# A change to a kernel

A Trainium2 kernel in Tile for eight cores. Each change is traced through the code before it is run; then its result is given, and at the end why.

## The reference

~~~python
import numpy as np
import jax
import jax.numpy as jnp
def _softmax(x, axis=-1):
    return jax.nn.softmax(x, axis=axis)
def _gelu(x):
    return jax.nn.gelu(x, approximate=True)
def _silu(x):
    return jax.nn.silu(x)
def _sigmoid(x):
    return jax.nn.sigmoid(x)
def _layernorm(x, axis=-1, eps=1e-05):
    m = jnp.mean(x, axis=axis, keepdims=True)
    v = jnp.var(x, axis=axis, keepdims=True)
    return (x - m) / jnp.sqrt(v + eps)
def _scatter_add(tgt, idx, src, axis=0):
    return tgt.at[idx].add(src)
def _segment_sum(src, seg, n):
    return jax.ops.segment_sum(src, seg, n)
kernel_name = 'mk_adaln_ffn_d1_seqx_r8_a5725b'
def setup_float32(seed: int=0):
    np.random.seed(seed)
    _w = jnp.asarray
    def _rec_inputs():
        import jax
        import jax.numpy as jnp
        _rk = jax.random.key(0)
        x = -0.000125 + 0.9999 * jax.random.normal(jax.random.fold_in(_rk, 1), (32, 128, 128), jnp.float32)
        _lenS = 128 - jax.random.randint(jax.random.fold_in(_rk, 7), (32,), 0, max(1, 128 // 4) + 1, jnp.int32)
        _lenS2 = 128 - jax.random.randint(jax.random.fold_in(_rk, 8), (32,), 0, max(1, 128 // 4) + 1, jnp.int32)
        cond_1024 = -0.00493535 + 1.00056 * jax.random.normal(jax.random.fold_in(_rk, 11), (32, 128), jnp.float32)
        return (x, cond_1024)
    x, cond_1024 = _rec_inputs()
    def _L0_cond_setup():
        import jax, jax.numpy as jnp
        import numpy as np
        import math
        N, T, D, H = (64, 64, 128, 128)
        key = jax.random.key(0)
        k1, k2, k3, k4 = jax.random.split(key, 4)
        x = jax.random.normal(k1, (N, T, D), dtype=jnp.float32)
        h0 = jax.random.normal(k2, (N, H), dtype=jnp.float32)
        Wx = jax.random.normal(k3, (D, 4 * H), dtype=jnp.float32) / math.sqrt(D)
        Wh = jax.random.normal(k4, (H, 4 * H), dtype=jnp.float32) / math.sqrt(H)
        b = jnp.zeros((4 * H,), dtype=jnp.float32)
        return {'x': x, 'h0': h0, 'Wx': Wx, 'Wh': Wh, 'b': b}
    _L0_cond_all = _L0_cond_setup()
    _L0_cond_in = {k: v for k, v in _L0_cond_all.items() if k in ('Wx', 'Wh', 'b')}
    del _L0_cond_all
    def _L0_ffn_setup():
        import jax, jax.numpy as jnp
        import numpy as np
        D, H, O, E, TOPK = (128, 512, 128, 8, 2)
        B, S = (4, 128)
        key = jax.random.key(0)
        ks = jax.random.split(key, 12)
        std = 0.02
        return {'hidden_states': jax.random.normal(ks[0], (B, S, D), dtype=jnp.float32), 'norm_weight': jnp.ones((D,), dtype=jnp.float32), 'router_w': jax.random.normal(ks[1], (E, D), dtype=jnp.float32) * std, 'sw1': jax.random.normal(ks[2], (D, H), dtype=jnp.float32) * (1.0 / np.sqrt(D)), 'sb1': jnp.zeros((H,), dtype=jnp.float32), 'sw2': jax.random.normal(ks[3], (H, O), dtype=jnp.float32) * (1.0 / np.sqrt(H)), 'sb2': jnp.zeros((O,), dtype=jnp.float32), 'ew1': jax.random.normal(ks[4], (E, D, H), dtype=jnp.float32) * (1.0 / np.sqrt(D)), 'eb1': jnp.zeros((E, H), dtype=jnp.float32), 'ew2': jax.random.normal(ks[5], (E, H, O), dtype=jnp.float32) * (1.0 / np.sqrt(H)), 'eb2': jnp.zeros((E, O), dtype=jnp.float32)}
    _L0_ffn_all = _L0_ffn_setup()
    _L0_ffn_in = {k: v for k, v in _L0_ffn_all.items() if k in ('norm_weight', 'router_w', 'sw1', 'sb1', 'sw2', 'sb2', 'ew1', 'eb1', 'ew2', 'eb2')}
    del _L0_ffn_all
    return {'x': x, 'cond_1024': cond_1024, 'L0_cond_Wx': _L0_cond_in['Wx'], 'L0_cond_Wh': _L0_cond_in['Wh'], 'L0_cond_b': _L0_cond_in['b'], 'L0_ffn_norm_weight': _L0_ffn_in['norm_weight'], 'L0_ffn_router_w': _L0_ffn_in['router_w'], 'L0_ffn_sw1': _L0_ffn_in['sw1'], 'L0_ffn_sb1': _L0_ffn_in['sb1'], 'L0_ffn_sw2': _L0_ffn_in['sw2'], 'L0_ffn_sb2': _L0_ffn_in['sb2'], 'L0_ffn_ew1': _L0_ffn_in['ew1'], 'L0_ffn_eb1': _L0_ffn_in['eb1'], 'L0_ffn_ew2': _L0_ffn_in['ew2'], 'L0_ffn_eb2': _L0_ffn_in['eb2']}
def reference_float32(x, cond_1024, L0_cond_Wx, L0_cond_Wh, L0_cond_b, L0_ffn_norm_weight, L0_ffn_router_w, L0_ffn_sw1, L0_ffn_sb1, L0_ffn_sw2, L0_ffn_sb2, L0_ffn_ew1, L0_ffn_eb1, L0_ffn_ew2, L0_ffn_eb2):
    import jax
    import jax.numpy as jnp
    def _L0_cond_ref(x, h0, Wx, Wh, b):
        import jax, jax.numpy as jnp
        import numpy as np
        import math
        N, T, D, H = (64, 64, 128, 128)
        Hdim = h0.shape[1]
        c0 = jnp.zeros_like(h0)
        xW = jnp.einsum('ntd,dk->tnk', x, Wx) + b
        def step(carry, xw_t):
            prev_h, prev_c = carry
            a = xw_t + prev_h @ Wh
            i = jax.nn.sigmoid(a[:, :Hdim])
            f = jax.nn.sigmoid(a[:, Hdim:2 * Hdim])
            o = jax.nn.sigmoid(a[:, 2 * Hdim:3 * Hdim])
            g = jnp.tanh(a[:, 3 * Hdim:])
            next_c = f * prev_c + i * g
            next_h = o * jnp.tanh(next_c)
            return ((next_h, next_c), next_h)
        _, hs = jax.lax.scan(step, (h0, c0), xW)
        return jnp.transpose(hs, (1, 0, 2))
    def _L0_ffn_ref(hidden_states, norm_weight, router_w, sw1, sb1, sw2, sb2, ew1, eb1, ew2, eb2):
        import jax, jax.numpy as jnp
        import numpy as np
        D, H, O, E, TOPK = (128, 512, 128, 8, 2)
        B, S = (4, 128)
        b, s, d = hidden_states.shape
        var = jnp.mean(jnp.square(hidden_states), axis=-1, keepdims=True)
        normed = hidden_states * jax.lax.rsqrt(var + 1e-08) * norm_weight
        shared = jnp.maximum(normed @ sw1 + sb1, 0.0) @ sw2 + sb2
        flat = normed.reshape(-1, d)
        T = flat.shape[0]
        probs = jax.nn.sigmoid(flat @ router_w.T)
        scores, idx = jax.lax.top_k(probs, TOPK)
        w = scores / (jnp.sum(scores, axis=-1, keepdims=True) + 1e-06)
        comb = jnp.zeros((T, E), dtype=flat.dtype)
        comb = comb.at[jnp.arange(T)[:, None], idx].add(w)
        h = jnp.maximum(jnp.einsum('td,edh->teh', flat, ew1) + eb1[None, :, :], 0.0)
        eo = jnp.einsum('teh,eho->teo', h, ew2) + eb2[None, :, :]
        routed = jnp.einsum('teo,te->to', eo, comb)
        return shared + routed.reshape(b, s, -1)
    x = x + _L0_ffn_ref(_L0_cond_ref(x, cond_1024, L0_cond_Wx, L0_cond_Wh, L0_cond_b), L0_ffn_norm_weight, L0_ffn_router_w, L0_ffn_sw1, L0_ffn_sb1, L0_ffn_sw2, L0_ffn_sb2, L0_ffn_ew1, L0_ffn_eb1, L0_ffn_ew2, L0_ffn_eb2)
    return x
_drawn_inputs = setup_float32
def setup_float32(seed=0):
    import zlib
    import numpy as np
    out = dict(_drawn_inputs(seed))
    spreads = {'L0_cond_b': (0.0, 0.1),
     'L0_ffn_norm_weight': (1.0, 0.2),
     'L0_ffn_sb1': (0.0, 0.1),
     'L0_ffn_sb2': (0.0, 0.1),
     'L0_ffn_eb1': (0.0, 0.1),
     'L0_ffn_eb2': (0.0, 0.1)}
    factors = {}
    for name, (base, spread) in spreads.items():
        noise = np.random.default_rng([zlib.crc32(name.encode()), seed]).standard_normal(out[name].shape)
        drawn = base * np.exp(spread * noise) if base else spread * noise
        out[name] = jnp.asarray(drawn.astype(out[name].dtype))
    for name, factor in factors.items():
        out[name] = (out[name] * factor).astype(out[name].dtype)
    return out
def setup_inputs():
    return {k: jnp.asarray(v).astype(jnp.bfloat16) for k, v in setup_float32(0).items()}
def reference(**inputs):
    out = reference_float32(**{k: v.astype(jnp.float32) for k, v in inputs.items()})
    return jax.tree.map(lambda v: v.astype(jnp.bfloat16), out)
~~~

## The kernel

This version passes the check below.

~~~python
import numpy as np
import ml_dtypes
import concourse.bass as bass
from concourse import mybir
from concourse.kernels.custom_comms.mesh import tile_mesh_allgather_device
ACT = mybir.ActivationFunctionType
ALU = mybir.AluOpType
F32, BF16, F16, I32 = mybir.dt.float32, mybir.dt.bfloat16, mybir.dt.float16, mybir.dt.int32
B, T = 4, 128
W, L, S = 24, 4, 26
GROUPS = [(0, 9), (9, 9), (18, 8)]
N = W + L
TP = W + L * S
TOL = 2.0 ** -8
E, H, D, C = 8, 512, 128, 4
def input_shard_spec():
    cores = ("core_a", "core_b", "hbm")
    return {"x": (cores, None, None), "cond_1024": (cores, None)}
def kernel(tc, ins, outs):
    nc = tc.nc
    x, out = ins["x"], outs[0]
    pe, act, dve, pool, sp = nc.tensor, nc.scalar, nc.vector, nc.gpsimd, nc.sync
    with tc.sbuf_pool(name="const", bufs=1) as cp, \
            tc.sbuf_pool(name="work", bufs=3) as wp, \
            tc.sbuf_pool(name="h1p", bufs=3) as hp:
        act.preload_act_table_set("sigmoid_and_others")
        xN = cp.tile([128, B, D], BF16, name="xN")
        sp.dma_start(out=xN[:], in_=x[:, :, :].rearrange("b t d -> t b d"))
        ident_d = nc.inline_tensor(np.eye(128, dtype=ml_dtypes.bfloat16), name="ident")
        ident = cp.tile([128, 128], BF16, name="identity")
        sp.dma_start(out=ident[:], in_=ident_d[:, :])
        wx = cp.tile([128, 512], BF16, name="wx")
        act.dma_start(out=wx[:], in_=ins["L0_cond_Wx"][:, :])
        wh = cp.tile([128, 512], BF16, name="wh")
        act.dma_start(out=wh[:], in_=ins["L0_cond_Wh"][:, :])
        RM = max(n for _, n in GROUPS) * B
        KB = 512 // (4 * RM)
        selv = np.zeros((4, 4, KB * RM), np.float32)
        selv[0, 0] = 0.5
        selv[1, 1] = 0.5
        selv[2, 3] = 0.5
        selv[3, 2] = 1.0
        sel_d = nc.inline_tensor(selv.reshape(4, -1).astype(ml_dtypes.bfloat16), name="sel")
        sel = cp.tile([128, 4, KB, RM], BF16, name="sel_t")
        brow = cp.tile([128, 128], BF16, name="brow")
        pool.memset(sel[:], 0.0)
        pool.memset(brow[:], 0.0)
        sp.dma_start(out=sel[0:4].rearrange("p g k r -> p (g k r)"), in_=sel_d[:, :])
        sp.dma_start(out=brow[0:4, :], in_=ins["L0_cond_b"][:].rearrange("(g d) -> g d", g=4))
        cond = cp.tile([B, D], BF16, name="cond")
        act.dma_start(out=cond[:], in_=ins["cond_1024"][:, :])
        w1 = cp.tile([128, E + 1, H], BF16, name="w1")
        sp.dma_start(out=w1[:, 0:E, :], in_=ins["L0_ffn_ew1"][:, :, :].rearrange("e d h -> d e h"))
        sp.dma_start(out=w1[:, E, :], in_=ins["L0_ffn_sw1"][:, :])
        w2 = cp.tile([128, E + 1, C, D], BF16, name="w2")
        sp.dma_start(out=w2[:, 0:E], in_=ins["L0_ffn_ew2"][:, :, :].rearrange("e (p c) o -> p e c o", c=C))
        sp.dma_start(out=w2[:, E], in_=ins["L0_ffn_sw2"][:, :].rearrange("(p c) o -> p c o", c=C))
        b1b = cp.tile([128, E + 1, C], BF16, name="b1b")
        sp.dma_start(out=b1b[:, 0:E], in_=ins["L0_ffn_eb1"][:, :].rearrange("e (p c) -> p e c", c=C))
        sp.dma_start(out=b1b[:, E], in_=ins["L0_ffn_sb1"][:].rearrange("(p c) -> p c", c=C))
        b2 = cp.tile([E + 1, D], BF16, name="b2")
        sp.dma_start(out=b2[0:E, :], in_=ins["L0_ffn_eb2"][:, :])
        sp.dma_start(out=b2[E:E + 1, :], in_=ins["L0_ffn_sb2"][:].rearrange("(a o) -> a o", a=1))
        rw = cp.tile([E, D], BF16, name="rw")
        sp.dma_start(out=rw[:], in_=ins["L0_ffn_router_w"][:, :])
        nwb = cp.tile([128, 1], BF16, name="nwb")
        sp.dma_start(out=nwb[:], in_=ins["L0_ffn_norm_weight"][:].rearrange("(p a) -> p a", a=1))
        wxs = cp.tile([128, 512], BF16, name="wxs")
        dve.tensor_scalar(wxs[:, 0:384], wx[:, 0:384], 0.5, None, ALU.mult)
        dve.tensor_copy(wxs[:, 384:512], wx[:, 384:512])
        whs = cp.tile([128, 512], BF16, name="whs")
        dve.tensor_scalar(whs[:, 0:384], wh[:, 0:384], 0.25, None, ALU.mult)
        dve.tensor_scalar(whs[:, 384:512], wh[:, 384:512], 0.5, None, ALU.mult)
        gcol = [slice(0, 128), slice(128, 256), slice(384, 512), slice(256, 384)]
        xT = cp.tile([128, B, TP], BF16, name="xT")
        if TP > T:
            pool.memset(xT[:, :, T:TP], 0.0)
        hnat, hsave, csave, cfin = [], [], [], []
        for g, (s0, n) in enumerate(GROUPS):
            hnat.append(cp.tile([128, B, L * (n - 1) + N], F16, name=f"hnat{g}"))
            hsave.append(cp.tile([128, B, n], F16, name=f"hsave{g}"))
            csave.append(cp.tile([128, B, n], F32, name=f"csave{g}"))
        def cell(bank4, hrhs, c_in, out_h, tag, R, shape):
            for g in range(4):
                pe.matmul(bank4(g, g + 1), whs[:, gcol[g]], hrhs, start=False, stop=True, skip_group_check=True)
            nst = wp.tile([128, 4, R], F32, name=f"st{tag}")
            act.activation(c_in[:, 0:3, :], bank4(0, 3), ACT.Tanh)
            og = wp.tile([128, R], F32, name=f"og{tag}")
            act.activation(og[:], bank4(3, 4), ACT.Tanh)
            pr = wp.tile([128, 2, R], F32, name=f"pr{tag}")
            dve.scalar_tensor_tensor(pr[:], c_in[:, 0:2, :], 1.0, c_in[:, 2:4, :], ALU.add, ALU.mult)
            dve.scalar_tensor_tensor(nst[:, 3, :], pr[:, 1, :], 0.5, pr[:, 0, :], ALU.mult, ALU.add)
            tcell = wp.tile([128, R], F32, name=f"tc{tag}")
            act.activation(tcell[:], nst[:, 3, :], ACT.Tanh, scale=0.5)
            dve.scalar_tensor_tensor(out_h, shape(og[:]), 1.0, shape(tcell[:]), ALU.add, ALU.mult)
            return nst
        with tc.psum_pool(name="px", bufs=1) as px, tc.psum_pool(name="pg", bufs=2) as pg:
            xps = px.tile([128, B, T], BF16, name="xps", tag="m")
            for b in range(B):
                pe.transpose(xps[:, b, :], xN[:, b, :], ident[:])
            dve.tensor_copy(xT[:, :, 0:T], xps[:])
            cps = px.tile([128, B], BF16, name="cps", tag="m")
            pe.transpose(cps[:], cond[:], ident[0:B, 0:B])
            h0 = cp.tile([128, B], F16, name="h0")
            dve.tensor_scalar(h0[:], cps[:], 2.0, None, ALU.mult)
            rps = px.tile([128, E], BF16, name="rps", tag="m")
            pe.transpose(rps[:], rw[:], ident[0:E, 0:E])
            rT = cp.tile([128, E], BF16, name="rT")
            dve.tensor_copy(rT[:], rps[:])
            banks = {}
            blocks = [(k0, min(KB, N - k0)) for k0 in range(0, N, KB)]
            def xpart(g, i):
                s0, n = GROUPS[g]
                R = n * B
                k0, m = blocks[i]
                bank = pg.tile([128, 4, KB, R], F32, name=f"bank{g}")
                banks[g, i] = bank
                pe.matmul(bank[:], brow[:], sel[:, :, :, 0:R], start=True, stop=False, skip_group_check=True)
                base = xT[:, 0:B, L * s0 + k0:L * s0 + k0 + m]
                rhs = bass.AP(base.tensor, base.offset, [base.ap[0], [1, m], [TP, B], [L, n]])
                for q in range(4):
                    pe.matmul(bank[:, q, 0:m, :], wxs[:, gcol[q]], rhs, start=False, stop=False,
                              skip_group_check=True)
            sts, hprev = [], []
            for g, (s0, n) in enumerate(GROUPS):
                st = wp.tile([128, 4, n * B], F32, name=f"st{g}")
                dve.memset(st[:, 3, :], 0.0)
                sts.append(st)
                hz = cp.tile([128, B, n], F16, name=f"hz{g}")
                pool.memset(hz[:], 0.0)
                if g == 0:
                    dve.tensor_copy(hz[:, :, 0], h0[:])
                hprev.append(hz[:])
                xpart(g, 0)
            for g in range(len(GROUPS)):
                xpart(g, 1)
            for i, (k0, m) in enumerate(blocks):
                for kk in range(m):
                    k = k0 + kk
                    for g, (s0, n) in enumerate(GROUPS):
                        bank = banks[g, i]
                        hv = hnat[g][:, :, k:k + L * (n - 1) + 1:L]
                        sts[g] = cell(lambda a, z: (bank[:, a, kk, :] if z == a + 1 else bank[:, a:z, kk, :]),
                                      hprev[g], sts[g], hv, g, n * B,
                                      lambda a: a.rearrange("p (b s) -> p b s", b=B))
                        hprev[g] = hv
                        if k == W - 1:
                            pool.tensor_copy(hsave[g][:], hv)
                            pool.tensor_copy(csave[g][:], sts[g][:, 3, :].rearrange("p (b s) -> p b s", b=B))
                if i + 2 < len(blocks):
                    for g in range(len(GROUPS)):
                        xpart(g, i + 2)
            for g, (s0, n) in enumerate(GROUPS):
                cfin.append(sts[g][:, 3, :].rearrange("p (b s) -> p b s", b=B))
        b1 = cp.tile([128, E + 1, C], F32, name="b1")
        pool.tensor_copy(b1[:], b1b[:])
        nws = cp.tile([128, 1], F32, name="nws")
        pool.tensor_scalar(nws[:], nwb[:], float(np.sqrt(128.0)), None, ALU.mult)
        ones = cp.tile([128, 128], BF16, name="ones")
        pool.memset(ones[:], 1.0)
        mhalf = cp.tile([128, 4], F32, name="mhalf")
        pool.memset(mhalf[:], -0.5)
        res = cp.tile([128, B, D], BF16, name="res")
        def ffn(pieces, tag, pz, po, pm):
            sq = cp.tile([128, B, T], BF16, name=f"sq{tag}")
            for lo, hi, src in pieces:
                dve.tensor_tensor(sq[:, :, lo:hi], src, src, ALU.mult)
            sps = pm.tile([128, 4], F32, name="sps", tag="m")
            for j in range(4):
                pe.matmul(sps[:, j:j + 1], sq[:, j, :], ones[:, 0:1], start=True, stop=True)
            ssum = cp.tile([128, 4], F32, name=f"ssum{tag}")
            dve.tensor_scalar(ssum[:], sps[:], 128 * 4e-8, None, ALU.add)
            rtok = cp.tile([128, 4], F32, name=f"rtok{tag}")
            pool.tensor_tensor(rtok[:], ssum[:], mhalf[:], ALU.pow)
            rtok16 = cp.tile([128, 4], F16, name=f"rtok16{tag}")
            pool.tensor_copy(rtok16[:], rtok[:])
            rs = pm.tile([128, B, T], F32, name="rs", tag="m")
            for j in range(4):
                pe.matmul(rs[:, j, :], rtok16[:, j:j + 1].broadcast_to([128, 128]), ident[:],
                          start=True, stop=True)
            hn = cp.tile([128, B, T], F16, name=f"hn{tag}")
            for lo, hi, src in pieces:
                dve.scalar_tensor_tensor(hn[:, :, lo:hi], src, nws[:], rs[:, :, lo:hi], ALU.mult, ALU.mult)
            hnf = hn[:].rearrange("p b t -> p (b t)")
            lps = pm.tile([128, 4, E], F32, name="lps", tag="m")
            for j in range(4):
                pe.matmul(lps[:, j, :], hn[:, j, :], rT[:], start=True, stop=True)
            prob = cp.tile([128, 4, E], F32, name=f"prob{tag}")
            act.activation(prob[:], lps[:], ACT.Sigmoid)
            m8 = cp.tile([128, 4, 8], F32, name=f"m8{tag}")
            for j in range(4):
                dve.max(m8[:, j, :], prob[:, j, :])
            den = cp.tile([128, 4], F32, name=f"den{tag}")
            dve.scalar_tensor_tensor(den[:], m8[:, :, 0], 1e-6, m8[:, :, 1], ALU.add, ALU.add)
            rden = cp.tile([128, 4], F32, name=f"rden{tag}")
            dve.reciprocal(rden[:], den[:])
            dve.memset(m8[:, :, 2:8], -1.0)
            rest = cp.tile([128, 4, E], F32, name=f"rest{tag}")
            for j in range(4):
                dve.match_replace(rest[:, j, :], m8[:, j, :], prob[:, j, :], 0.0)
            comb = cp.tile([128, 4, E], F32, name=f"comb{tag}")
            dve.tensor_tensor(comb[:], prob[:], rest[:], ALU.subtract)
            dve.tensor_tensor(comb[:], comb[:], rden[:].unsqueeze(2).broadcast_to([128, 4, E]), ALU.mult)
            comb9 = cp.tile([128, 4, E + 1], BF16, name=f"comb9{tag}")
            dve.memset(comb9[:, :, E:E + 1], 1.0)
            dve.tensor_copy(comb9[:, :, 0:E], comb[:])
            cT = pm.tile([E + 1, 512], BF16, name="cT", tag="m")
            for j in range(4):
                pe.transpose(cT[:, 128 * j:128 * j + 128], comb9[:, j, :], ident[:])
            combT = cp.tile([E + 1, 512], BF16, name=f"combT{tag}")
            dve.tensor_copy(combT[:], cT[:])
            acc = cp.tile([128, 4, D], F32, name=f"acc{tag}")
            for e in range(E + 1):
                h1 = hp.tile([128, C, 512], BF16, name="h1")
                for c in range(C):
                    z = pz.tile([128, 512], F32, name="z")
                    pe.matmul(z[:], w1[:, e, c::C], hnf, start=True, stop=True)
                    if c != 3:
                        act.activation(h1[:, c, :], z[:], ACT.Relu, bias=b1[:, e, c:c + 1])
                    else:
                        dve.tensor_scalar(h1[:, c, :], z[:], b1[:, e, c:c + 1], 0.0, ALU.add, ALU.max)
                o = po.tile([128, 4, D], F32, name="o")
                for j in range(4):
                    cols = slice(128 * j, 128 * j + 128)
                    if e == E:
                        pe.matmul(o[:, j, :], combT[:, cols], b2[:], start=True, stop=False)
                    for c in range(C):
                        pe.matmul(o[:, j, :], h1[:, c, cols], w2[:, e, c, :], start=(c == 0 and e != E),
                                  stop=(c == C - 1))
                if e == E:
                    dve.tensor_tensor(res[:], o[:], acc[:], ALU.add)
                else:
                    for j in range(4):
                        dve.scalar_tensor_tensor(acc[:, j, :], o[:, j, :], comb[:, j, e:e + 1],
                                                 xN[:, j, :] if e == 0 else acc[:, j, :], ALU.mult, ALU.add)
        pieces = []
        for g, (s0, n) in enumerate(GROUPS):
            lo = 0 if g == 0 else L * s0 + W
            hi = min(T, L * (s0 + n) + W)
            pieces.append((lo, hi, hnat[g][:, :, lo - L * s0:hi - L * s0]))
        with tc.psum_pool(name="pz", bufs=4) as pz, tc.psum_pool(name="po", bufs=2) as po, \
                tc.psum_pool(name="pm", bufs=2) as pm:
            NB = S - 1
            diff = cp.tile([128, 2, B, NB], F32, name="diff")
            for g, (s0, n) in enumerate(GROUPS):
                lo = W - 1 + L
                hf = hnat[g][:, :, lo:lo + L * (n - 1) + 1:L]
                nxt = [(s0, n - 1, hsave[g][:, :, 1:n], csave[g][:, :, 1:n], 0)]
                if g + 1 < len(GROUPS):
                    nxt.append((s0 + n - 1, 1, hsave[g + 1][:, :, 0:1], csave[g + 1][:, :, 0:1], n - 1))
                for d0, m, hs, cs, o0 in nxt:
                    pool.tensor_tensor(diff[:, 0, :, d0:d0 + m], hf[:, :, o0:o0 + m], hs, ALU.subtract)
                    pool.tensor_tensor(diff[:, 1, :, d0:d0 + m], cfin[g][:, :, o0:o0 + m], cs, ALU.subtract)
            dfl = diff[:].rearrange("p a b s -> p (a b s)")
            good = cp.tile([128, 2 * B * NB], BF16, name="good")
            pool.tensor_tensor(dfl, dfl, dfl, ALU.mult)
            pool.tensor_scalar(good[:], dfl, TOL * TOL, None, ALU.is_le)
            cnt = pm.tile([1, 2 * B * NB], F32, name="cnt", tag="m")
            pe.matmul(cnt[:], ones[:, 0:1], good[:], start=True, stop=True)
            tot = cp.tile([1, 1], F32, name="tot")
            dve.reduce_sum(tot[:], cnt[:], axis=mybir.AxisListType.X)
            flag = cp.tile([1, 1], I32, name="flag")
            dve.tensor_scalar(flag[:], tot[:], float(128 * 2 * B * NB) - 0.5, None, ALU.is_lt)
            ffn(pieces, "", pz, po, pm)
            _, (bad,) = nc.values_load_multi_w_load_instructions(flag[0:1, 0:1], min_val=0, max_val=1)
            with tc.If(bad > 0):
                hseq = cp.tile([128, T, B], F16, name="hseq")
                hst = cp.tile([128, B], F16, name="hst")
                cst = cp.tile([128, 4, B], F32, name="cst")
                dve.tensor_copy(hst[:], h0[:])
                dve.memset(cst[:, 3, :], 0.0)
                with tc.For_i(0, T, 1) as t:
                    bk = pm.tile([128, 4, B], F32, name="bk", tag="m")
                    pe.matmul(bk[:], brow[:], sel[:, :, 0, 0:B], start=True, stop=False, skip_group_check=True)
                    for q in range(4):
                        pe.matmul(bk[:, q, :], wxs[:, gcol[q]], xT[:, :, bass.ds(t, 1)], start=False, stop=False,
                                  skip_group_check=True)
                    nst = cell(lambda a, z: (bk[:, a, :] if z == a + 1 else bk[:, a:z, :]),
                               hst[:], cst, hst[:], "f", B, lambda a: a)
                    dve.tensor_copy(cst[:, 3, :], nst[:, 3, :])
                    pool.tensor_copy(hseq[:, bass.ds(t, 1), :].rearrange("p a b -> p (a b)"), hst[:])
                ffn([(0, T, hseq[:].rearrange("p t b -> p b t"))], "f", pz, po, pm)
        every = cp.tile([128, 8, B, D], BF16, name="every")
        tile_mesh_allgather_device(tc, every[:].rearrange("p r j d -> p r (j d)"),
                                   res[:].rearrange("p j d -> p (j d)"), "R p f -> S p R f",
                                   replica_groups=[list(range(8))])
        o4 = out[:, :, :].rearrange("g t d -> t g d")
        ev = every[:].rearrange("p r j d -> p (r j) d")
        for q, eng in enumerate((sp, act)):
            eng.dma_start(out=o4[:, 16 * q:16 * q + 16], in_=ev[:, 16 * q:16 * q + 16])
~~~

## The check

Each version is built for the chip and then run in the instruction-level simulator with its race detector on. The run must end, and the outputs must be finite and agree with the reference within bounds. A version can fail by a data race, a semaphore race, a deadlock, NaN or inf, wrong values, a read of memory that it has not written, or a refusal by the build. The simulator fills memory that was never written with NaN and refuses most reads of bytes that still belong to an earlier tile. Tile gives a tile its slot at its first write; tiles of one tag take their slots in the order in which the code first writes them, while other ready work may be reordered; a deadlock over slots is found when the kernel is built. The race detector takes semaphore waits and drains, with what follows from them, as order. Queue order serves between TensorE's matmuls and transposes, except in the row-tile case below; on another engine it does not order a compute instruction's write after an earlier compute instruction's read, whatever the distance. It also counts as data races, when nothing orders them, two engines on one PSUM bank and 32-partition quadrant, reads included; two matmuls from different row tiles of one tiling mode into one bank and quadrant; and two Pool instructions in which different Q7 cores both read or both write the same 16 partitions, the cores being counted from each operand's start partition. A wait on an engine's compute instruction covers its earlier compute instructions. Most reads of SBUF or PSUM bytes last written under another tensor's name are refused, padding included.

## Change 1, to the kernel above

~~~diff
--- before.py
+++ after.py
@@ -110,17 +110,22 @@
             banks = {}
             blocks = [(k0, min(KB, N - k0)) for k0 in range(0, N, KB)]
             def xpart(g, i):
+                if i >= len(blocks):
+                    return []
                 s0, n = GROUPS[g]
                 R = n * B
                 k0, m = blocks[i]
                 bank = pg.tile([128, 4, KB, R], F32, name=f"bank{g}")
                 banks[g, i] = bank
-                pe.matmul(bank[:], brow[:], sel[:, :, :, 0:R], start=True, stop=False, skip_group_check=True)
                 base = xT[:, 0:B, L * s0 + k0:L * s0 + k0 + m]
                 rhs = bass.AP(base.tensor, base.offset, [base.ap[0], [1, m], [TP, B], [L, n]])
-                for q in range(4):
-                    pe.matmul(bank[:, q, 0:m, :], wxs[:, gcol[q]], rhs, start=False, stop=False,
+                def xm(q):
+                    pe.matmul(bank[:, q, 0:m, :], wxs[:, gcol[q]], rhs, start=(q == 0), stop=False,
                               skip_group_check=True)
+                def bm(q):
+                    pe.matmul(bank[:, q, 0:m, :], brow[:], sel[:, q, 0:m, 0:R], start=False, stop=False,
+                              skip_group_check=True)
+                return [(f, q) for q in range(4) for f in (xm, bm)]
             sts, hprev = [], []
             for g, (s0, n) in enumerate(GROUPS):
                 st = wp.tile([128, 4, n * B], F32, name=f"st{g}")
@@ -131,25 +136,26 @@
                 if g == 0:
                     dve.tensor_copy(hz[:, :, 0], h0[:])
                 hprev.append(hz[:])
-                xpart(g, 0)
-            for g in range(len(GROUPS)):
-                xpart(g, 1)
+                for f, q in xpart(g, 0):
+                    f(q)
             for i, (k0, m) in enumerate(blocks):
+                todo = [xpart(g, i + 1) for g in range(len(GROUPS))]
                 for kk in range(m):
                     k = k0 + kk
                     for g, (s0, n) in enumerate(GROUPS):
                         bank = banks[g, i]
                         hv = hnat[g][:, :, k:k + L * (n - 1) + 1:L]
-                        sts[g] = cell(lambda a, z: (bank[:, a, kk, :] if z == a + 1 else bank[:, a:z, kk, :]),
-                                      hprev[g], sts[g], hv, g, n * B,
-                                      lambda a: a.rearrange("p (b s) -> p b s", b=B))
+                        with tc.high_priority(offset=300):
+                            sts[g] = cell(lambda a, z: (bank[:, a, kk, :] if z == a + 1 else bank[:, a:z, kk, :]),
+                                          hprev[g], sts[g], hv, g, n * B,
+                                          lambda a: a.rearrange("p (b s) -> p b s", b=B))
                         hprev[g] = hv
+                        td = todo[g]
+                        for f, q in td[len(td) * kk // m:len(td) * (kk + 1) // m]:
+                            f(q)
                         if k == W - 1:
                             pool.tensor_copy(hsave[g][:], hv)
                             pool.tensor_copy(csave[g][:], sts[g][:, 3, :].rearrange("p (b s) -> p b s", b=B))
-                if i + 2 < len(blocks):
-                    for g in range(len(GROUPS)):
-                        xpart(g, i + 2)
             for g, (s0, n) in enumerate(GROUPS):
                 cfin.append(sts[g][:, 3, :].rearrange("p (b s) -> p b s", b=B))
         b1 = cp.tile([128, E + 1, C], F32, name="b1")
~~~

### Trace

1. Hunks in order.
 - `xpart`: returns `[]` past the last block. The whole-bank bias matmul is gone. Closures `xm(q)` and `bm(q)` write `bank[:, q, 0:m, :]` (pool `pg`, tags `bank0..2`), and only `xm(0)` has `start=True`. Eight pairs are returned.
 - Set-up loop: block 0's pairs run at once, and the early `xpart(g, 1)` is removed.
 - Main loop: `todo` holds block i+1's pairs, `cell` sits inside `tc.high_priority(offset=300)`, and slices of `td` follow each cell. The `xpart(g, i + 2)` tail is removed.

2. Sizes. `RM` = 9·4 = 36 and `KB` = 512//144 = 3. `N` = 28, so `blocks` is (0,3), (3,3), …, (24,3), (27,1): ten blocks. A bank tile is 4·3·36·4 = 1728 bytes for groups 0 and 1, and 1536 bytes for group 2, so one PSUM bank each. Three tags with two buffers take six banks and `px` one, seven of eight. Nothing grows.

3. Is every pair emitted before its block is consumed? With `len(td)` = 8 and m = 3 the slices are 0:2, 2:5 and 5:8. That gives xm0, bm0; then xm1, bm1, xm2; then bm2, xm3, bm3. Block 0 runs in set-up. Blocks 1 to 8 are filled during blocks 0 to 7, and block 9 during block 8, which also has m = 3. In block 9 (m = 1) `xpart(g, 10)` returns `[]`, and the slice 0:0 of an empty list is legal. All are filled in time.

4. Closure capture: `bank`, `m`, `R` and `rhs` are locals of each `xpart` call, so later calls do not rebind them. The outer `m` in the slice bounds is block i's own, as the slicing needs. The `lambda` given to `cell` is called inside that call, with the current `bank` and `kk`.

5. Written bits. `xm(0)` with `start=True` writes columns 0 to 107 of group 0's bank. The Trainium skill's PSUM page states that such a matmul clears the bits, not data, of the whole 2 KiB bank on the quadrants written; M = 128 covers all four. `bm(0)` then adds. `xm(1)` at columns 108 to 215 finds clear bits, so it overwrites the data of the slot's previous tile and sets bits; `bm(1)` adds. `q` = 2 and 3 go the same way. The four `whs` matmuls later add to set bits. That is the page's idiom of one `first_mm` per bank with disjoint columns for later groups. No stale value enters the sum.

6. That result needs `xm(0)` ahead of every other write in its bank. Could the scheduler move `xm(1)` first? Its bits would then be cleared by `xm(0)`, `bm(1)` would overwrite, and the x part of gate 1 would be lost: on a chip, wrong values. The columns are disjoint, so no byte overlap orders the pair; the old bias matmul covered all the columns that were read. Tile's same-bank tracking gives two TensorE instructions within a tensor queue order. The operands agree as well: `xm(0)` and `xm(1)` both read columns inside `wxs[:, 0:384]`, `xT` and the same free slot, so `xm(1)` is never ready sooner, and `xm(0)` was traced first. `xm(2)` reads `wxs[:, 384:512]`, written by the following DVE `tensor_copy` and thus not ahead. The skill's PSUM page adds that matmuls start and complete in program order, so queue order suffices for the landing order.

7. `bm(q)` against `xm(q)`: both write the same columns, so the overlap orders them. The priority boost cannot put a cell's `whs` matmul ahead either, because `bank4(g, g + 1)` lies inside `bank[:, g, 0:m, :]` for `kk` < m. If a cell's gate 0 matmul ran before `xm(1)`, it would touch only gate 0's columns, after the clear.

8. Bias values. `sel` keeps rows 0 to 3 for the four gate chunks of `brow`, zero elsewhere from the `memset`. `sel[:, q, 0:m, 0:R]` is [128, m, R] with steps 36 and 1, matching the output [128, m, R]. For gate index 2, `selv[3, 2] = 1.0` picks chunk 3, agreeing with `gcol[2]` = 384:512. Group 2 uses R = 32 of 36. Both operands are bf16 in SBUF and at most 108 columns stream, so the operands are legal. The sum is the old one with another order of fp32 additions.

9. Columns now unwritten: in block 9 only kk = 0 is filled, where the old bias matmul wrote all three. Readers are `bank[:, 0:3, 0, :]` and `bank[:, 3, 0, :]` through the two Tanh activations. The access pattern steps from gate to gate and skips kk = 1 and 2, so neither NaN nor another tile's data is read.

10. Slot reuse. Block i+1's bank takes block i−1's slot at `xm(0)`, first written after group g's kk = 0 cell of block i. The last readers of block i−1 are ACT Tanh reads of its final kk, traced before. The release makes PE wait for them, so no PE write meets an ACT read in one bank. Meanwhile ACT reads block i in the other slot. First writes per tag stay in block order.

11. Does the boost make a slot cycle? `st{g}` rotates three buffers; an old one is freed by the next cell's `pr` read, plus at k = 23 the Pool copy to `csave`. That copy depends only on its own cell and waits for nothing later. The PE-queued `xm(0)` waits only on earlier ACT reads, and cells of block i never wait for block i+1's parts. No cycle forms. The final `cfin` views hold one buffer per tag, with no later allocation of that tag, since the fallback's tag is `stf`.

12. `tc.high_priority(offset=300)` is a builder call whose body is not printed; the Trainium skill does not say what it does. By name it changes priorities, and the dependencies traced above do not rest on priority.

13. The end: `hsave`, `csave`, `diff` and the fallback are untouched. The fallback's own bias matmul still uses `sel[:, :, 0, 0:B]` with `start=True` over its whole tile.

14. Weighing: the riskiest new access is `xm(1)` with `start=False` onto columns never written under this tile. It is closed by `start=(q == 0)` clearing the whole bank, with same-bank TensorE queue order. What remains is a scheduler that reorders disjoint writes, which would give wrong values on a chip. The forecast is a pass.

Verdict before the run: it passes the check (chance of passing: 83 in 100).

### Result

The version passed the check.

## Why change 1 passed

A near version gave wrong values:

~~~text
AssertionError: relative error 6.816950e-01 > 2e-2
assert 0.6816950131498587 < 0.02
~~~

From that version to this one:

~~~diff
--- before.py
+++ after.py
@@ -121,5 +121,5 @@
                 rhs = bass.AP(base.tensor, base.offset, [base.ap[0], [1, m], [TP, B], [L, n]])
                 def xm(q):
-                    pe.matmul(bank[:, q, 0:m, :], wxs[:, gcol[q]], rhs, start=True, stop=False,
+                    pe.matmul(bank[:, q, 0:m, :], wxs[:, gcol[q]], rhs, start=(q == 0), stop=False,
                               skip_group_check=True)
                 def bm(q):
@@ -146,7 +146,8 @@
                         bank = banks[g, i]
                         hv = hnat[g][:, :, k:k + L * (n - 1) + 1:L]
-                        sts[g] = cell(lambda a, z: (bank[:, a, kk, :] if z == a + 1 else bank[:, a:z, kk, :]),
-                                      hprev[g], sts[g], hv, g, n * B,
-                                      lambda a: a.rearrange("p (b s) -> p b s", b=B))
+                        with tc.high_priority(offset=300):
+                            sts[g] = cell(lambda a, z: (bank[:, a, kk, :] if z == a + 1 else bank[:, a:z, kk, :]),
+                                          hprev[g], sts[g], hv, g, n * B,
+                                          lambda a: a.rearrange("p (b s) -> p b s", b=B))
                         hprev[g] = hv
                         td = todo[g]
~~~

The risky place is the first write of each gate in a fresh bank tile, now that the bias matmul over the whole tile is gone. The line that keeps it right is `start=(q == 0)`: only `xm(0)` clears written bits. The rule is in the Trainium skill's PSUM page: a starting matmul clears the bits, not the data, of the whole 2 KiB bank on the quadrants it writes; a later matmul without start overwrites where the bit is clear and adds where it is set. So `xm(1)` to `xm(3)` overwrite old slot data, and `bm(q)` and the `whs` matmuls add.

The near version had `start=True` in every `xm(q)`. There `xm(3)`, emitted after gates 0 to 2 had received x and bias, cleared their bits. The cell's `whs` matmuls with `start=False` then overwrote those sums; only index 3, `gcol[3]`, kept its x part and bias. The result is finite and wrong, matching relative error 6.816950e-01 with no race or NaN reported. Likely the recurrence, fed almost nothing, agreed between windows, so `flag` did not send the run to the fallback (not shown by the message).

The `tc.high_priority(offset=300)` hunk changes no operand or start flag, so it does not account for the lost sums.

On a chip. No chip run of this version is shown, and a pass in the simulator leaves that open.

The trace in hindsight. Steps 5 and 6 decided it: one clear by `xm(0)` on disjoint gate columns, ahead of the other writes. The recount agrees: blocks (0,3) to (24,3) and (27,1), ten in all; tiles of 4·3·36·4 = 1728 and 4·3·32·4 = 1536 bytes; slices 0:2, 2:5, 5:8 of eight entries.

Step 6 rests partly on how the builder orders ready TensorE work, and step 12 on the unprinted body of `high_priority`. The pass settles both for this build in the simulator; it does not show that another schedule would keep `xm(0)` first. Step 6 named wrong values as the failure if the clear came late; the near version shows that kind of loss through repeated clears.

To carry over. When a whole-bank starting matmul is split into matmuls on disjoint columns of one PSUM bank, and later matmuls still add to all those columns, check that exactly the first carries start and that it stays first, since each start clears the bits of all the bank's columns on the quadrants written.
